# A change to a kernel

A Trainium2 kernel in raw Bass. Each change is traced through the code before it is run; then its result is given, and at the end why.

## The inputs

From the reference program:

~~~python
kernel_name = 'mk_vit_tower_cls_d1_tok_img256_3d28b0'
~~~

The reference program's inputs, by name, type and shape:

~~~text
x: float32 [2, 64, 64, 256]
cls_tok: float32 [1, 1, 256]
L0_tok_qkv_w: float32 [768, 256]
L0_tok_qkv_b: float32 [768]
L0_tok_proj_w: float32 [256, 256]
L0_tok_proj_b: float32 [256]
L0_attn_ke_w1: float32 [256, 256]
L0_attn_ke_b1: float32 [256]
L0_attn_ke_w2: float32 [256, 16]
L0_attn_ke_b2: float32 [16]
L0_attn_qe_w1: float32 [256, 256]
L0_attn_qe_b1: float32 [256]
L0_attn_qe_w2: float32 [256, 16]
L0_attn_qe_b2: float32 [16]
L0_attn_v_w: float32 [256, 256]
L0_attn_v_b: float32 [256]
L0_attn_out_ln_g: float32 [256]
L0_attn_out_ln_b: float32 [256]
L0_attn_out_w: float32 [256, 256]
L0_attn_out_b: float32 [256]
L0_attn_set_weights: float32 [4]
L0_attn_pos_weight: float32 []
L0_attn_gate_w1: float32 [256, 128]
L0_attn_gate_b1: float32 [128]
L0_attn_gate_w2: float32 [128, 1]
L0_attn_gate_b2: float32 [1]
L0_attn_lke_w1: float32 [256, 256]
L0_attn_lke_b1: float32 [256]
L0_attn_lke_w2: float32 [256, 16]
L0_attn_lke_b2: float32 [16]
L0_attn_surprise_scale: float32 []
L0_attn_surprise_bias: float32 []
L0_attn_resonance_scale: float32 []
L0_attn_resonance_threshold: float32 []
L0_attn_ltm_weight: float32 []
L0_attn_pos_freqs: float32 [16]
L0_attn_ltm_binding_mem: complex64 [16, 256]
L0_attn_ltm_count: float32 []
L0_ffn_attention_mask: float32 [8, 1, 1, 4096]
L0_ffn_wr: float32 [256, 1]
L0_ffn_br: float32 [1]
L0_ffn_w1: float32 [256, 1024]
L0_ffn_b1: float32 [1024]
L0_ffn_w2: float32 [1024, 256]
L0_ffn_b2: float32 [256]
~~~

## The kernel

This version passes the check below. Parts that the changes do not touch are left out, as marked.

~~~python
from contextlib import ExitStack
import numpy as np
import concourse.bass as bass
from concourse import mybir
ALU = mybir.AluOpType
ACT = mybir.ActivationFunctionType
AX_X = mybir.AxisListType.X
F32 = mybir.dt.float32
F32R = mybir.dt.float32r
BF16 = mybir.dt.bfloat16
I32 = mybir.dt.int32
P = 128
B, IMG, DIM = 2, 64, 256
KC = DIM // P
WIN, HEADS = 8, 8
HD = DIM // HEADS
WTOK = WIN * WIN
NPAIR = B * IMG * IMG // P
UNIT = 4
NUNIT = NPAIR // UNIT
UTOK = UNIT * P
TPB = IMG * IMG // P
# ... lines 23 to 26 left out
C_ID, C_TRI, C_STRICT, C_ONES = 0, P, 2 * P, 3 * P
# ... lines 28 to 39 left out
C_LOW = C_HIGH + COLS
C_BASE = C_LOW + COLS
NPLACE = C_BASE + B * PACK
def after(eng, sem, value):
    if not isinstance(value, int) or value > 0:
        eng.wait_ge(sem, value)
HI, LO = 0, 1
def high(ap):
    return ap.bitcast(F32)
def parts(f):
    return f(HI), f(LO)
def product(nc, out, lhs, rhs, start, stop):
    nc.tensor.matmul(out, lhs[HI], rhs[HI], start=start, stop=False)
    nc.tensor.matmul(out, lhs[HI], rhs[LO], start=False, stop=False)
    return nc.tensor.matmul(out, lhs[LO], rhs[HI], start=False, stop=stop)
def tokenizer(nc, g, a):
    with ExitStack() as ctx:
        sb = lambda name, shape, dt=F32: ctx.enter_context(nc.sbuf_tensor(name, shape, dt))
        sem = lambda name: ctx.enter_context(nc.semaphore(name))
        spare = g["V"]
        at = [0]
        def early(n, m):
            at[0] += n * m
            return spare[:, at[0] - n * m:at[0]].rearrange("p (k n) -> p k n", n=m)
        wqkv = early(KC, 3 * DIM)
        enc_w = [early(n, m) for n, m in ((KC, NHID * P), (KC, DIM), (NHID, NCOL))]
        wqkv_hl = sb("wqkv_hl", [P, 2, KC, 3 * DIM], F32R)
        wproj = sb("wproj", [P, KC, DIM])
        x_t, enc_hl = a["x_t"], (g["enc_w1"], g["enc_wv"], g["enc_w2"])
        xt = early(UNIT, KC * P).rearrange("p j (k n) -> p j k n", k=KC)
        xt_hl = sb("xt_hl", [P, 2, 2, KC, P], F32R)
        rope_c, rope_s, qk_rot = (early(1, 2 * DIM)[:, 0] for _ in range(3))
        q_t = sb("q_t", [P, KC, P])
        k_blk = early(KC, 8 * WTOK).rearrange("p k (w h n) -> p k w h n", w=2, h=4)
        v_half = early(UNIT, 2 * P).rearrange("p j (w n) -> p j w n", w=2)
        probs = sb("probs", [P, HEADS, WTOK])
        smax = sb("smax", [P, HEADS])
        ssum = sb("ssum", [P, HEADS])
        sinv = sb("sinv", [P, HEADS])
        p_t = sb("p_t", [P, 4, 2, WTOK])
        o_t = early(KC, UTOK)
        enc_loaded, enc_high = sem("enc_loaded"), sem("enc_high")
        w_loaded, w_high, w_split, x_high, x_split = sem("w_loaded"), sem("w_high"), sem("w_split"), sem("x_high"), sem("x_split")
        x_loaded = [sem(f"x_loaded{j}") for j in range(UNIT)]
        qk_ready, v_ready, tq_ready, sc_ready = sem("qk_ready"), sem("v_ready"), sem("tq_ready"), sem("sc_ready")
        pt_ready, av_ready, proj_ready = sem("pt_ready"), sem("av_ready"), sem("proj_ready")
        rope_done, rope_added, v_copied, qt_copied = sem("rope_done"), sem("rope_added"), sem("v_copied"), sem("qt_copied")
        kblk_done, max_done, sub_done, exp_done, sum_done = sem("kblk_done"), sem("max_done"), sem("sub_done"), sem("exp_done"), sem("sum_done")
        inv_done = sem("inv_done")
        p_ready, pt_copied, out0_copied, out1_copied = sem("p_ready"), sem("pt_copied"), sem("out0_copied"), sem("out1_copied")
        h_copied = sem("h_copied")
        ps_qk, ps_v, ps_tq, ps_sc, ps_pt, ps_av0, ps_av1, ps_proj = g["bank"]
        const, h, raw = g["const"], g["h"], g["raw"]
        ident = const[:, C_ID:C_ID + P]
        cos = const[:, C_COS:C_COS + HD]
        sin = const[:, C_SIN:C_SIN + HD]
        ones3, bias3 = g["ones3"], g["bias3"]
        LAST = NPAIR
        def live(s, lag):
            return not isinstance(s, int) or 0 <= s - lag < LAST
        def steps(eng, step):
            for s in range(2 * UNIT):
                step(s, s % UNIT, s // UNIT)
            with eng.Fori(2, NUNIT) as u:
                for j in range(UNIT):
                    step(u * UNIT + j, j, u)
            for s in range(LAST, LAST + 4):
                step(s, s % UNIT, NUNIT)
        def split_steps(eng, step):
            for s in range(UNIT):
                step(s, s, 0)
            with eng.Fori(1, NUNIT - 1) as u:
                for j in range(UNIT):
                    step(u * UNIT + j, j, u)
            for s in range(LAST - UNIT, LAST + 4):
                step(s, s % UNIT, s // UNIT)
        def next_x(s, j, u, split):
            if not isinstance(s, int) or s + 1 < LAST:
                split(s + 1, (j + 1) % UNIT, u + (j + 1) // UNIT)
        def o_rows(q, c, pair):
# ... lines 120 to 127 stand in the diff
                sp.dma_start(wqkv[:, :, :], a["qkv_w"].rearrange("(k p) n -> p k n", p=P)).then_inc(w_loaded, 16)
                sp.dma_start(wproj[:, :, :], a["proj_w"].rearrange("(k p) n -> p k n", p=P)).then_inc(w_loaded, 16)
                for j in range(UNIT):
                    sp.dma_start(xt[:, j, :, :], x_t[:, 0:1, j * P:(j + 1) * P]
                                 .rearrange("(k p) a n -> p k (a n)", p=P)).then_inc(x_loaded[j], 16)
                for w, name in zip(enc_w, ("enc_w1", "enc_wv", "enc_w2")):
                    sp.dma_start(w[:, :, :], a[name].rearrange("(k p) n -> p k n", p=P)).then_inc(enc_loaded, 16)
                with sp.Fori(1, NUNIT) as u:
                    for j in range(UNIT):
                        sp.wait_ge(x_split, u * UNIT + j - 3)
                        sp.dma_start(xt[:, j, :, :], x_t[:, bass.ds(u, 1), j * P:(j + 1) * P]
                                     .rearrange("(k p) a n -> p k (a n)", p=P)).then_inc(x_loaded[j], 16)
            @block.tensor
            def _(pe):
                pe.wait_ge(w_loaded, 32)
                pe.wait_ge(w_split, 1)
                def project(u, half):
                    if half:
                        pe.wait_ge(h_copied, (u - 1) * 2 + half)
                    for i in range(2):
                        po, tile = ps_proj[:, i * DIM:(i + 1) * DIM], 2 * half + i
                        for k in range(KC):
                            nc.tensor.matmul(po, o_t[:, k, tile * P:(tile + 1) * P], wproj[:, k, :], start=(k == 0), stop=False)
                        t = nc.tensor.matmul(po, ones3[:, :], bias3[:, 3 * DIM:4 * DIM], start=False, stop=True)
                    t.then_inc(proj_ready, 1)
                def step(s, j, u):
                    if live(s, 1):
                        pe.wait_ge(rope_added, s)
                        after(pe, kblk_done, s - 1)
                        for c in range(4):
                            t = nc.tensor.transpose(ps_tq[:, c * P:(c + 1) * P], qk_rot[:, c * P:(c + 1) * P], ident)
                        t.then_inc(tq_ready, 1)
                    if live(s, 0):
                        pe.wait_ge(x_split, s + 1)
                        after(pe, rope_done, s)
                        for k in range(KC):
# ... lines 164 to 184 stand in the diff
                        after(pe, sub_done, s - 1)
                        for w in range(2):
                            for c in range(KC):
                                t = nc.tensor.matmul(ps_sc[w * WTOK:(w + 1) * WTOK, :].rearrange("p (t c n) -> p t c n", t=4, c=KC)[:, :, c, :],
# ... lines 189 to 213 stand in the diff
                    if live(s, 1):
                        dve.wait_ge(tq_ready, s)
                        dve.wait_ge(qt_copied, s)
                        after(dve, sc_ready, s - 1)
                        for c in range(KC):
                            kt = ps_tq[:, (2 + c) * P:(3 + c) * P].rearrange("p (w n) -> p w n", w=2)
                            mask = const[:, C_HEAD:C_HEAD + 4]
                            t = nc.vector.tensor_tensor(k_blk[:, c, :, :, :], kt.unsqueeze(2).to_broadcast([P, 2, 4, WTOK]),
                                                        mask.unsqueeze(1).unsqueeze(3).to_broadcast([P, 2, 4, WTOK]), ALU.mult)
                        t.then_inc(kblk_done, 1)
                    if live(s, 0):
                        dve.wait_ge(qk_ready, s + 1)
                        after(dve, rope_added, s)
                        z = ps_qk[:, :].rearrange("p (a n) -> p a n", n=HD)
                        nc.vector.tensor_tensor(rope_c.rearrange("p (a n) -> p a n", n=HD), z,
                                                cos.unsqueeze(1).to_broadcast([P, 2 * HEADS, HD]), ALU.mult)
                        rs = rope_s.rearrange("p (a n) -> p a n", n=HD)
                        for e in range(2):
# ... lines 232 to 237 stand in the diff
                        nc.vector.tensor_reduce(smax[:, :], sc, AX_X, ALU.max).then_inc(max_done, 1)
                        dve.wait_ge(max_done, s)
# ... lines 240 to 255 stand in the diff
                        nc.vector.tensor_reduce(ssum[:, :], probs[:, :, :], AX_X, ALU.add).then_inc(sum_done, 1)
                        dve.wait_ge(sum_done, s)
                        after(dve, p_ready, s - 1)
                        nc.vector.reciprocal(sinv[:, :], ssum[:, :]).then_inc(inv_done, 1)
                steps(dve, step)
                for t in range(LAST + 4 - BEHIND, LAST):
                    statistics(t)
                nc.vector.bn_stats(raw[:, CLS * 6:NT * 6], h[:, CLS * DIM:NT * DIM])
            @block.gpsimd
            def _(pool):
                def low_x(s, j, u):
                    pool.wait_ge(x_high, s + 1)
                    nc.gpsimd.tensor_tensor(xt_hl[:, j % 2, LO], xt[:, j], high(xt_hl[:, j % 2, HI]), ALU.subtract).then_inc(x_split, 1)
                def step(s, j, u):
                    next_x(s, j, u, low_x)
                    if live(s, 0):
                        pool.wait_ge(rope_done, s + 1)
                        after(pool, tq_ready, s)
                        nc.gpsimd.tensor_tensor(qk_rot, rope_c, rope_s, ALU.add).then_inc(rope_added, 1)
                    if live(s, 1):
                        pool.wait_ge(inv_done, s)
                        nc.gpsimd.tensor_tensor(probs[:, :, :], probs[:, :, :], sinv[:, :].unsqueeze(2).to_broadcast([P, HEADS, WTOK]),
                                                ALU.mult).then_inc(p_ready, 1)
                low_x(0, 0, 0)
                split_steps(pool, step)
                for i in range(len(enc_w)):
                    pool.wait_ge(enc_high, i + 1)
                    nc.gpsimd.tensor_tensor(enc_hl[i][:, LO], enc_w[i][:, :, :], high(enc_hl[i][:, HI]), ALU.subtract)
            @block.scalar
            def _(act):
                act.wait_ge(w_loaded, 32)
                nc.scalar.activation(wqkv_hl[:, HI], wqkv[:, :, :], ACT.Copy).then_inc(w_high, 1)
                def move_h(u, half):
                    act.wait_ge(proj_ready, (u - 1) * 2 + half + 1)
                    nc.scalar.activation(h[:, bass.ds(((u - 1) * 2 + half) * 2 * DIM, 2 * DIM)], ps_proj[:, :], ACT.Copy).then_inc(h_copied, 1)
                def high_x(s, j, u):
                    act.wait_ge(x_loaded[j], u * 16 + 16)
                    after(act, v_ready, s - 1)
                    nc.scalar.activation(xt_hl[:, j % 2, HI], xt[:, j], ACT.Copy).then_inc(x_high, 1)
                def step(s, j, u):
                    next_x(s, j, u, high_x)
                    if live(s, 1):
# ... lines 298 to 303 stand in the diff
                        for c in range(KC):
                            for w in range(2):
# ... lines 306 to 313 stand in the diff
                        nc.scalar.activation(p_t[:, :, :, :], ps_pt[:, :].rearrange("p (c w n) -> p c w n", c=4, w=2), ACT.Copy).then_inc(pt_copied, 1)
# ... lines 315 to 329 stand in the diff
                            nc.scalar.activation(part[:, HI], w, ACT.Copy).then_inc(enc_high, 1)
                high_x(0, 0, 0)
                split_steps(act, step)
NHID = 7
PLANES, SETS = 16, 4
JOINT = PLANES // SETS
NPH = 2 * (JOINT + PLANES) + PLANES
COL_K, COL_Q, COL_L, COL_G = 0, JOINT + PLANES, 2 * (JOINT + PLANES), NPH
NCOL = NPH + 1
KF = 2 * (JOINT + PLANES)
PF = 2 * PLANES
LT = P - PF
MAGIC = 1.5 * 2.0 ** 23
PI = float(np.float32(np.pi))
def normaliser(nc, g, block_name):
    with ExitStack() as ctx:
        sb = lambda name, shape, dt=F32: ctx.enter_context(nc.sbuf_tensor(name + block_name, shape, dt))
        sem = lambda name: ctx.enter_context(nc.semaphore(name + block_name))
        raw, mean, rstd = g["raw"], g["mean"], g["rstd"]
        view = raw[:, :].rearrange("p (t f) -> p t f", f=6)
        dif, var = sb("dif", [P, NT]), sb("var", [P, NT])
        step_done, var_ready, std_ready = sem("ln_step_done"), sem("var_ready"), sem("std_ready")
        with nc.Block() as block:
            @block.vector
            def _(dve):
                nc.vector.tensor_tensor(mean[:, :], view[:, :, 1], view[:, :, 4], ALU.add)
                nc.vector.tensor_tensor(dif[:, :], view[:, :, 1], view[:, :, 4], ALU.subtract)
                nc.vector.tensor_tensor(var[:, :], view[:, :, 2], view[:, :, 5], ALU.add).then_inc(step_done, 1)
                dve.wait_ge(step_done, 1)
                nc.vector.tensor_scalar(mean[:, :], mean[:, :], 0.5, None, ALU.mult)
                nc.vector.tensor_tensor(dif[:, :], dif[:, :], dif[:, :], ALU.mult)
                nc.vector.tensor_scalar(var[:, :], var[:, :], 1.0 / DIM, EPS, ALU.mult, ALU.add).then_inc(step_done, 1)
                dve.wait_ge(step_done, 2)
                nc.vector.scalar_tensor_tensor(out=var[:, :], in0=dif[:, :], scalar=0.25, in1=var[:, :],
                                               op0=ALU.mult, op1=ALU.add).then_inc(var_ready, 1)
                dve.wait_ge(std_ready, 1)
                nc.vector.reciprocal(rstd[:, :], var[:, :])
            @block.scalar
            def _(act):
                act.wait_ge(var_ready, 1)
                nc.scalar.activation(var[:, :], var[:, :], ACT.Sqrt).then_inc(std_ready, 1)
def encoders(nc, g, a):
    with ExitStack() as ctx:
        sb = lambda name, shape, dt=F32: ctx.enter_context(nc.sbuf_tensor(name, shape, dt))
        sem = lambda name: ctx.enter_context(nc.semaphore(name))
        EU, RING, BUF = 2, 4, 3
        SPLIT = NHID - 1
        UNITS, ETOK = NPAIR // EU, EU * P
        w1, wv, w2 = g["enc_w1"], g["enc_wv"], g["enc_w2"]
        b1 = sb("enc_b1", [P, NHID])
        b2 = sb("enc_b2", [NCOL, 2])
        xn = sb("xn", [P, EU, DIM])
        xn_t = sb("xn_t", [P, 2, KC, ETOK], F32R)
        hid = sb("hid", [P, BUF, ETOK])
        hid_hl = sb("hid_hl", [P, 2, SPLIT, ETOK], F32R)
        ph_t = sb("ph_t", [P, ETOK])
        b_loaded, b2_ready = sem("enc_b_loaded"), sem("b2_ready")
        xn_ready, xt_ready, xt_high, xt_split = sem("xn_ready"), sem("xt_ready"), sem("xt_high"), sem("xt_split")
        hid_ready, gelu_done, hid_high, hid_split = sem("hid_ready"), sem("gelu_done"), sem("hid_high"), sem("hid_split")
        v_ready, v_copied = sem("ev_ready"), sem("ev_copied")
        l2_begun = sem("l2_begun")
        l2_ready, tanh_done, pht_ready, ph_copied = sem("l2_ready"), sem("tanh_done"), sem("pht_ready"), sem("ph_copied")
        ps_t, ps_v, ps_l2, ps_ph = g["bank"][0:4]
        ring = g["bank"][4:8]
        h, V, th, mean, rstd, ident = g["h"], g["V"], g["th"], g["mean"], g["rstd"], g["const"][:, C_ID:C_ID + P]
        ones3, bias3 = g["ones3"], g["bias3"]
        is_cls = lambda u: isinstance(u, int) and u == UNITS
        first = lambda u: isinstance(u, int) and u == 0
        tiles = lambda u: 1 if is_cls(u) else EU
        def tokens(u, ap):
            return ap[:, :].rearrange("p (k n) -> p k n", k=KC)[:, :, 0:tiles(u) * P]
        def order(eng, unit):
            unit(0)
            with eng.Fori(1, UNITS - 1) as u:
                unit(u)
            unit(UNITS - 1)
            unit(UNITS)
        with nc.Block() as block:
            @block.sync
            def _(sp):
                for dst, src in ((b1[:, :], a["enc_b1"]), (b2[:, :], a["enc_b2"])):
                    sp.dma_start(dst, src).then_inc(b_loaded, 16)
            @block.vector
            def _(dve):
# ... lines 414 to 436 left out
                def unit(u):
# ... lines 438 to 452 left out
                    nc.vector.tensor_copy(V[:, bass.ds(u * EU * DIM, n)], ps_v[:, 0:n]).then_inc(v_copied, 1)
# ... lines 454 to 456 left out
            def _(act):
                def high_xt(u):
# ... lines 459 to 461 left out
                    nc.scalar.activation(xn_t[:, HI, :, 0:n], tokens(u, ps_t), ACT.Copy).then_inc(xt_high, 1)
                def high_hid(u, c):
# ... lines 464 to 467 left out
                    nc.scalar.activation(hid_hl[:, HI, c % SPLIT, 0:n], hid[:, c % BUF, 0:n], ACT.Copy).then_inc(hid_high, 1)
# ... lines 469 to 495 left out
            def _(pe):
                def turn(u):
                    pe.wait_ge(xn_ready, u + 1)
                    after(pe, xt_split, u)
                    for k in range(KC):
                        for i in range(tiles(u)):
                            t = nc.tensor.transpose(ps_t[:, (k * EU + i) * P:(k * EU + i + 1) * P], xn[:, i, k * P:(k + 1) * P], ident)
                    t.then_inc(xt_ready, 1)
                def turn_phases(u):
                    pe.wait_ge(tanh_done, u + 1)
                    after(pe, ph_copied, u)
                    for i in range(tiles(u)):
                        t = nc.tensor.transpose(ps_ph[:, i * P:(i + 1) * P], ph_t[:, i * P:(i + 1) * P], ident)
                    t.then_inc(pht_ready, 1)
                def unit(u):
# ... lines 511 to 530 left out
                    after(pe, v_copied, u)
# ... lines 532 to 550 left out
def prologue(nc, g, a):
    with ExitStack() as ctx:
        sb = lambda name, shape, dt=F32: ctx.enter_context(nc.sbuf_tensor(name, shape, dt))
        sem = lambda name: ctx.enter_context(nc.semaphore(name))
# ... lines 555 to 660 left out
def phasors(nc, g):
    with ExitStack() as ctx:
        sb = lambda name, shape, dt=F32: ctx.enter_context(nc.sbuf_tensor(name, shape, dt))
        sem = lambda name: ctx.enter_context(nc.semaphore(name))
# ... lines 665 to 677 left out
        with nc.Block() as block:
            @block.vector
            def _(dve):
# ... lines 681 to 689 left out
                for q, c in enumerate((COL_K, COL_Q)):
# ... lines 691 to 696 left out
                for q, c in enumerate((COL_K, COL_Q)):
# ... lines 698 to 708 left out
                half = 2 * JOINT * TPB
                for b in range(B):
                    n = V.tensor_tensor_scan(tot[:, b * half:(b + 1) * half], const[:, C_SEG:C_SEG + half],
                                             ps_tot[:, b * half:(b + 1) * half], 0.0, ALU.mult, ALU.add)
# ... lines 713 to 743 left out
            def _(act):
# ... lines 745 to 749 left out
                nc.scalar.activation(g["jcls"][:, :].rearrange("p (c f) -> p c f", c=2), trig[:, CLS, :, 0:JOINT], ACT.Copy).then_inc(trig_ready, 1)
# ... lines 751 to 757 left out
            def _(pe):
                pe.wait_ge(trig_ready, 2)
                for b in range(B):
                    for c in range(2):
                        keys = trig[:, b * TPB:(b + 1) * TPB, c, COL_K:COL_K + JOINT].rearrange("p t f -> p f t")
                        at = (b * 2 + c) * JOINT * TPB
                        for dst, col in ((ps_pre, C_STRICT), (ps_tot, C_ONES)):
                            n = nc.tensor.matmul(dst[:, at:at + JOINT * TPB], const[:, col:col + P], keys, start=True, stop=True)
                n.then_inc(sums_ready, 1)
def retrieval(nc, g, a):
    with ExitStack() as ctx:
        sb = lambda name, shape, dt=F32: ctx.enter_context(nc.sbuf_tensor(name, shape, dt))
        sem = lambda name: ctx.enter_context(nc.semaphore(name))
        kq, st, post, trig, V, h, raw = g["kq"], g["st"], g["post"], g["trig"], g["V"], g["h"], g["raw"]
        wg, gg, sc, const, wout, ones3, bias3 = g["wg"], g["gg"], g["sc"], g["const"], g["wout"], g["ones3"], g["bias3"]
        ident = const[:, C_ID:C_ID + P]
# ... lines 774 to 800 left out
        def live(s, lag, n):
            return not isinstance(s, int) or 0 <= s - lag < n
        def two_before(no, t):
            return no if isinstance(t, int) and t == 0 else no - 1
        with nc.Block() as block:
# ... lines 806 to 818 left out
            def _(pool):
                def wide(column):
                    return column.unsqueeze(2).to_broadcast([P, 2, KF // 2])
                def step(n0, t0, s, n, b, q):
                    if live(s, 0, n):
# ... lines 824 to 826 left out
                        if isinstance(s, int) and s == 0:
# ... lines 828 to 830 left out
                        elif not (isinstance(s, int) and s < 3):
# ... lines 832 to 843 left out
            def _(pe):
                def step(n0, t0, s, n, b, q):
                    m = q % 2
                    if live(s, 0, n):
# ... lines 848 to 850 left out
                        nc.tensor.transpose(ps_kq[:, 0:P], kq[:, q, 0, :], ident)
                        nc.tensor.transpose(ps_kq[:, P:2 * P], kq[:, q, 1, :], ident).then_inc(kqt_ready, 1)
                    if b is not None and isinstance(s, int) and s == 2:
# ... lines 854 to 857 left out
                    if live(s, 2, n):
# ... lines 859 to 870 left out
                    if live(s, 1, n):
# ... lines 872 to 875 left out
                    if live(s, 3, n):
# ... lines 877 to 879 left out
                        for k in range(KC):
                            x = nc.tensor.transpose(ps_yt[:, k * P:(k + 1) * P], y[:, 1 - m, k * P:(k + 1) * P], ident)
                        x.then_inc(yt_ready, 1)
                    if live(s, 4, n):
# ... lines 884 to 891 left out
            def _(act):
                def step(n0, t0, s, n, b, q):
                    m = q % 2
                    if b is not None and isinstance(s, int) and s == 2:
                        act.wait_ge(state_ready, b * STATES + 1)
                        nc.scalar.activation(st[0:LT, 0, :], ps_state[0:LT, 0:DIM], ACT.Copy).then_inc(state_copied, 1)
                    if live(s, 0, n):
# ... lines 899 to 901 left out
                        nc.scalar.activation(kq_t[:, m, :, :], ps_kq[:, 0:2 * P].rearrange("p (c n) -> p c n", c=2), ACT.Copy).then_inc(kqt_copied, 1)
                    if live(s, 2, n):
                        no, t = n0 + s - 2, s - 2
                        if b is not None:
                            act.wait_ge(state_ready, b * STATES + t + 2)
                            nc.scalar.activation(st[0:LT, 1 - m, :], ps_state[0:LT, 0:DIM], ACT.Copy).then_inc(state_copied, 1)
# ... lines 908 to 910 left out
                    if live(s, 3, n):
# ... lines 912 to 914 left out
                        nc.scalar.activation(y_t[:, 1 - m, :, :], ps_yt[:, 0:DIM].rearrange("p (k n) -> p k n", k=KC), ACT.Copy).then_inc(yt_copied, 1)
                order(act, step)
            @block.vector
            def _(dve):
# ... lines 919 to 928 left out
                def step(n0, t0, s, n, b, q):
                    behind = live(s, 4, n) and not (isinstance(s, int) and s == 4)
# ... lines 931 to 935 left out
                    def normalise():
                        if live(s, 3, n):
# ... lines 938 to 942 left out
                    if live(s, 1, n):
                        normalise()
                    if live(s, 2, n):
# ... lines 946 to 950 left out
                    if live(s, 1, n):
# ... lines 952 to 954 left out
                        mask = ident if b is None else const[:, C_TRI:C_TRI + P]
# ... lines 956 to 960 left out
                    if live(s, 2, n):
# ... lines 962 to 964 left out
                    if live(s, 4, n):
# ... lines 966 to 969 left out
                    if live(s, 2, n):
# ... lines 971 to 973 left out
                    if live(s, 4, n):
# ... lines 975 to 977 left out
                        if isinstance(s, int) and s == n + 3:
# ... lines 979 to 986 left out
def router(nc, g, a, out):
    with ExitStack() as ctx:
        sb = lambda name, shape, dt=F32: ctx.enter_context(nc.sbuf_tensor(name, shape, dt))
        sem = lambda name: ctx.enter_context(nc.semaphore(name))
# ... lines 991 to 1018 left out
        with nc.Block() as block:
            @block.sync
            def _(sp):
# ... lines 1022 to 1034 left out
                sp.wait_ge(base_ready, NUNIT + 1)
                for b in range(B):
                    sp.dma_start(rows[b * SEQ:b * SEQ + 1, :], h[0:1, CLS * DIM:NT * DIM]).then_inc(base_stored, 16)
            def two_at_a_time(eng, unit):
                unit(0, 0)
                unit(1, 1)
                with eng.Fori(1, NUNIT // 2) as r:
                    unit(r * 2, 0)
                    unit(r * 2 + 1, 1)
                unit(NUNIT, 0)
            @block.scalar
            def _(act):
                act.wait_ge(w_loaded, 3 * 16)
                for name in ("ffn_w1", "ffn_w2"):
                    nc.scalar.activation(g[name + "_hl"][:, HI], g[name][:, :, :], ACT.Copy).then_inc(w_high, 1)
                def normalise(u, m):
                    after(act, base_ready, u - 1)
                    for i in range(1 if isinstance(u, int) and u == NUNIT else UNIT):
# ... lines 1053 to 1059 left out
            def _(pool):
                for i, name in enumerate(("ffn_w1", "ffn_w2")):
                    pool.wait_ge(w_high, i + 1)
                    nc.gpsimd.tensor_tensor(g[name + "_hl"][:, LO], g[name][:, :, :], high(g[name + "_hl"][:, HI]), ALU.subtract)
                def add(u, m):
                    n = 1 if isinstance(u, int) and u == NUNIT else UNIT
# ... lines 1066 to 1071 left out
            def _(dve):
# ... lines 1073 to 1143 left out
                for b in range(B):
                    for e, c in enumerate((C_HIGH, C_LOW)):
# ... lines 1146 to 1175 left out
def feed_forward(nc, g, a, out):
    with ExitStack() as ctx:
        sb = lambda name, shape, dt=F32: ctx.enter_context(nc.sbuf_tensor(name, shape, dt))
        sem = lambda name: ctx.enter_context(nc.semaphore(name))
# ... lines 1180 to 1198 left out
        idx, ident = g["idx"], g["const"][:, C_ID:C_ID + P]
# ... lines 1200 to 1202 left out
        first = lambda u: isinstance(u, int) and u == 0
        exists = lambda u: not isinstance(u, int) or u < UNITS
# ... lines 1205 to 1212 left out
        def dmas(u, m):
            return 16 * UNIT * ((u - m) // 2) if isinstance(u, int) else (u - m) * (16 * UNIT // 2)
        with nc.Block() as block:
# ... lines 1216 to 1250 left out
            def _(dve):
# ... lines 1252 to 1279 left out
                def low_xt(u):
                    dve.wait_ge(xt_high, u + 1)
                    for k, src in enumerate((ps_t0, ps_t1)):
# ... lines 1283 to 1317 left out
            def _(act):
# ... lines 1319 to 1321 left out
                def high_xt(u):
                    act.wait_ge(xt_ready, u + 1)
                    after(act, hid_ready, u * FC)
                    for k, src in enumerate((ps_t0, ps_t1)):
                        t = nc.scalar.activation(xn_t[:, HI, k, :], src[:, :], ACT.Copy)
                    t.then_inc(xt_high, 1)
                def high_hid(u, c):
                    act.wait_ge(gelu_done, u * FC + c + 1)
                    nc.scalar.activation(hid_hl[:, HI, c, :], hid[:, c % RING, :], ACT.Copy).then_inc(hid_high, 1)
# ... lines 1331 to 1352 left out
            def _(pe):
                def turn(u):
                    pe.wait_ge(xn_ready, u + 1)
                    after(pe, xt_split, u)
                    for k, dst in enumerate((ps_t0, ps_t1)):
                        for i in range(UNIT):
                            t = nc.tensor.transpose(dst[:, i * P:(i + 1) * P], xn[:, i, k * P:(k + 1) * P], ident)
# ... lines 1360 to 1385 left out
def constants():
# ... lines 1387 to 1392 left out
    half = HD // 2
    inv_freq = (1.0 / 10000.0 ** (np.arange(0, half, 2, dtype=np.float32) / half)).astype(np.float32)
    row, col = (p % WTOK) // WIN, p % WIN
# ... lines 1396 to 1464 left out
def kernel(**inputs):
# ... lines 1466 to 1481 left out
    arrays = {
# ... lines 1483 to 1485 left out
        "x_t": i["x"].reshape(B, IMG // w, w, IMG // w, w, DIM).transpose(5, 0, 1, 3, 2, 4).reshape(DIM, NUNIT, UTOK),
# ... lines 1487 to 1514 left out
~~~

## The check

Each version is built for the chip and then run in the instruction-level simulator with its race detector on. The run must end, and the outputs must be finite and agree with the reference within bounds. A version can fail by a data race, a semaphore race, a deadlock, NaN or inf, wrong values, a read of memory that it has not written, or a refusal by the build. The simulator fills memory that was never written with NaN and refuses most reads of bytes that still belong to an earlier tile. The race detector takes semaphore waits and drains, with what follows from them, as order. Queue order serves between TensorE's matmuls and transposes, except in the row-tile case below; on another engine it does not order a compute instruction's write after an earlier compute instruction's read, whatever the distance. It also counts as data races, when nothing orders them, two engines on one PSUM bank and 32-partition quadrant, reads included; two matmuls from different row tiles of one tiling mode into one bank and quadrant; and two Pool instructions in which different Q7 cores both read or both write the same 16 partitions, the cores being counted from each operand's start partition. A wait on an engine's compute instruction covers its earlier compute instructions. Most reads of SBUF or PSUM bytes last written under another tensor's name are refused, padding included.

## Change 1, to the kernel above

~~~diff
--- before.py
+++ after.py
@@ -120,8 +120,8 @@
             return o_t[q * HD:(q + 1) * HD, c, :].rearrange("p (r w n) -> p w r n", r=WIN, w=WIN)[:, 2 * pair:2 * pair + 2]
         def o_head(ps, q):
             return ps[q * HD:(q + 1) * HD, :].rearrange("p (w h r n) -> p w h r n", w=2, h=4, r=WIN)[:, :, q]
-        def unit_done(s, j):
-            return j == 2 and (not isinstance(s, int) or s >= UNIT)
+        def unit_done(s, j, half):
+            return j == 2 + half and (not isinstance(s, int) or s >= UNIT)
         with nc.Block() as block:
             @block.sync
             def _(sp):
@@ -164,21 +164,25 @@
                             product(nc, ps_qk[:, :], parts(lambda c: xt_hl[:, j % 2, c, k, :]),
                                     parts(lambda c: wqkv_hl[:, c, k, 0:2 * DIM]), k == 0, False)
                         nc.tensor.matmul(ps_qk[:, :], ones3[:, :], bias3[:, 0:2 * DIM], start=False, stop=True).then_inc(qk_ready, 1)
+                    if unit_done(s, j, 1):
+                        project(u, 1)
+                    if live(s, 3):
+                        pe.wait_ge(pt_copied, s - 2)
+                        pe.wait_ge(v_copied, s - 2)
+                        after(pe, out0_copied, s - 3)
+                        after(pe, out1_copied, s - 3)
+                        for c, dst in enumerate((ps_av0, ps_av1)):
+                            for w in range(2):
+                                t = nc.tensor.matmul(dst[:, w * 256:(w + 1) * 256],
+                                                     v_half[c * WTOK:(c + 1) * WTOK, (j - 3) % UNIT, w, :],
+                                                     p_t[c * WTOK:(c + 1) * WTOK, :, w, :], start=True, stop=True)
+                        t.then_inc(av_ready, 1)
+                    if live(s, 0):
                         after(pe, v_copied, s)
                         for k in range(KC):
                             product(nc, ps_v[:, 0:DIM], parts(lambda c: xt_hl[:, j % 2, c, k, :]),
                                     parts(lambda c: wqkv_hl[:, c, k, 2 * DIM:3 * DIM]), k == 0, False)
                         nc.tensor.matmul(ps_v[:, 0:DIM], ones3[:, :], bias3[:, 2 * DIM:3 * DIM], start=False, stop=True).then_inc(v_ready, 1)
-                    if unit_done(s, j):
-                        pe.wait_ge(out0_copied, (u - 1) * UNIT + UNIT)
-                        pe.wait_ge(out1_copied, (u - 1) * UNIT + UNIT)
-                        project(u, 0)
-                    if live(s, 2):
-                        pe.wait_ge(p_ready, s - 1)
-                        after(pe, pt_copied, s - 2)
-                        for c in range(4):
-                            t = nc.tensor.transpose(ps_pt[:, c * P:(c + 1) * P], probs[:, 2 * c:2 * c + 2, :], ident)
-                        t.then_inc(pt_ready, 1)
                     if live(s, 1):
                         pe.wait_ge(qt_copied, s)
                         pe.wait_ge(kblk_done, s)
@@ -189,25 +193,22 @@
                                                      q_t[:, c, w * WTOK:(w + 1) * WTOK],
                                                      k_blk[:, c, w, :, :], start=True, stop=True)
                         t.then_inc(sc_ready, 1)
-                    if unit_done(s, j):
-                        project(u, 1)
                     if live(s, 2):
-                        pe.wait_ge(pt_copied, s - 1)
-                        pe.wait_ge(v_copied, s - 1)
-                        after(pe, out0_copied, s - 2)
-                        after(pe, out1_copied, s - 2)
-                        for c, dst in enumerate((ps_av0, ps_av1)):
-                            for w in range(2):
-                                t = nc.tensor.matmul(dst[:, w * 256:(w + 1) * 256],
-                                                     v_half[c * WTOK:(c + 1) * WTOK, (j - 2) % UNIT, w, :],
-                                                     p_t[c * WTOK:(c + 1) * WTOK, :, w, :], start=True, stop=True)
-                        t.then_inc(av_ready, 1)
+                        pe.wait_ge(p_ready, s - 1)
+                        after(pe, pt_copied, s - 2)
+                        for c in range(4):
+                            t = nc.tensor.transpose(ps_pt[:, c * P:(c + 1) * P], probs[:, 2 * c:2 * c + 2, :], ident)
+                        t.then_inc(pt_ready, 1)
+                    if unit_done(s, j, 0):
+                        pe.wait_ge(out0_copied, (u - 1) * UNIT + UNIT)
+                        pe.wait_ge(out1_copied, (u - 1) * UNIT + UNIT)
+                        project(u, 0)
                 steps(pe, step)
             @block.vector
             def _(dve):
                 dve.wait_ge(w_high, 1)
                 nc.vector.tensor_tensor(wqkv_hl[:, LO], wqkv[:, :, :], high(wqkv_hl[:, HI]), ALU.subtract).then_inc(w_split, 1)
-                BEHIND = 2 * UNIT - 1
+                BEHIND = 2 * UNIT
                 def statistics(t):
                     nc.vector.bn_stats(raw[:, bass.ds(t * 6, 6)], h[:, bass.ds(t * DIM, DIM)])
                 def step(s, j, u):
@@ -232,6 +233,13 @@
                             t = nc.vector.tensor_tensor(rs[:, :, e::2], z[:, :, 1 - e::2],
                                                         sin[:, e::2].unsqueeze(1).to_broadcast([P, 2 * HEADS, HD // 2]), ALU.mult)
                         t.then_inc(rope_done, 1)
+                    if live(s, 3):
+                        dve.wait_ge(av_ready, s - 2)
+                        for q in range(4):
+                            t = nc.vector.tensor_copy(
+                                o_rows(q, 0, (j - 3) % UNIT),
+                                o_head(ps_av0, q))
+                        t.then_inc(out0_copied, 1)
                     if live(s, 1):
                         dve.wait_ge(sc_ready, s)
                         sc = ps_sc[:, :].rearrange("p (h n) -> p h n", h=HEADS)
@@ -240,16 +248,9 @@
                         after(dve, pt_ready, s - 1)
                         nc.vector.tensor_tensor(probs[:, :, :], sc, smax[:, :].unsqueeze(2).to_broadcast([P, HEADS, WTOK]),
                                                 ALU.subtract).then_inc(sub_done, 1)
-                    if live(s, 2):
-                        dve.wait_ge(av_ready, s - 1)
-                        for q in range(4):
-                            t = nc.vector.tensor_copy(
-                                o_rows(q, 0, (j - 2) % UNIT),
-                                o_head(ps_av0, q))
-                        t.then_inc(out0_copied, 1)
                     if not isinstance(s, int) or s >= BEHIND:
                         if j == BEHIND % UNIT:
-                            dve.wait_ge(h_copied, u * 2)
+                            dve.wait_ge(h_copied, (u - 1) * 2)
                         statistics(s - BEHIND)
                     if live(s, 1):
                         dve.wait_ge(exp_done, s)
@@ -298,6 +299,15 @@
                         act.wait_ge(tq_ready, s)
                         after(act, sc_ready, s - 1)
                         nc.scalar.activation(q_t[:, :, :], ps_tq[:, 0:2 * P].rearrange("p (k n) -> p k n", k=KC), ACT.Copy).then_inc(qt_copied, 1)
+                    if unit_done(s, j, 1):
+                        move_h(u, 1)
+                    if live(s, 3):
+                        act.wait_ge(av_ready, s - 2)
+                        for q in range(4):
+                            t = nc.scalar.activation(
+                                o_rows(q, 1, (j - 3) % UNIT),
+                                o_head(ps_av1, q), ACT.Copy)
+                        t.then_inc(out1_copied, 1)
                     if live(s, 0):
                         act.wait_ge(v_ready, s + 1)
                         after(act, av_ready, s - 3)
@@ -306,8 +316,6 @@
                                 t = nc.scalar.activation(v_half[c * WTOK:(c + 1) * WTOK, j, w, :],
                                                          ps_v[w * WTOK:(w + 1) * WTOK, c * P:(c + 1) * P], ACT.Copy)
                         t.then_inc(v_copied, 1)
-                    if unit_done(s, j):
-                        move_h(u, 0)
                     if live(s, 2):
                         act.wait_ge(pt_ready, s - 1)
                         after(act, av_ready, s - 2)
@@ -315,15 +323,8 @@
                     if live(s, 1):
                         act.wait_ge(sub_done, s)
                         nc.scalar.activation(probs[:, :, :], probs[:, :, :], ACT.Exp, scale=SCALE).then_inc(exp_done, 1)
-                    if unit_done(s, j):
-                        move_h(u, 1)
-                    if live(s, 2):
-                        act.wait_ge(av_ready, s - 1)
-                        for q in range(4):
-                            t = nc.scalar.activation(
-                                o_rows(q, 1, (j - 2) % UNIT),
-                                o_head(ps_av1, q), ACT.Copy)
-                        t.then_inc(out1_copied, 1)
+                    if unit_done(s, j, 0):
+                        move_h(u, 0)
                     if isinstance(s, int) and s == UNIT - 1:
                         act.wait_ge(enc_loaded, len(enc_w) * 16)
                         for part, w in zip(enc_hl, enc_w):
~~~

### Trace

1. Hunks in order.
- `unit_done(s, j, half)`: true at j = 2 + half, so half 1 moves to j = 3.
- PE step: `project(u, 1)` goes after QK. AV goes from lag 2 to lag 3 and ahead of V (`ps_av0`, `ps_av1`, `v_half`, `p_t`). The `ps_pt` transposes go after the scores, and `project(u, 0)` goes last.
- DVE: `BEHIND` goes from 7 to 8. The out0 copy goes to lag 3, ahead of the maximum. The `h_copied` wait goes from `u * 2` to `(u - 1) * 2`.
- ACT: `move_h(u, 1)` and the out1 copy (lag 3) go before the V copy, and `move_h(u, 0)` goes after exp.

2. Constants: NPAIR = 2*64*64/128 = 64, so LAST = 64 and NUNIT = 16. `steps` runs s = 0..7, then u = 2..15 (s = 8..63), then s = 64..67 with u = 16. `split_steps` runs 0..3, 4..59, 60..67. With lag 3, pair 63 falls at s = 66, inside both tails. Symbolic steps begin at s = 4 on ACT, where lag 3 is live, so `live` returning True is right there.

3. Are `v_half` slots safe at lag 3? ACT writes slot j at step s under `after(act, av_ready, s - 3)`. At s = 8, slot 0 held pair 4, whose AV raises `av_ready` to 5, and the wait is for 5. AV at s = 7 reads slot (3 - 3) % 4 = 0, pair 4. PE waits `v_copied >= s - 2` = 5, which covers pairs 0..4. Four slots suffice.

4. Is `p_t` safe as a single buffer? At s = 7, AV of pair 4 waits `pt_copied >= 5`, i.e. pairs 0..4 copied. ACT's copy of pair 5 at s = 7 waits `av_ready >= s - 2` = 5, so it follows that AV. `ps_pt` for pair 5 is written after `pt_copied >= 5`. This closes.

5. Are the AV banks safe? AV of pair 4 waits `out0_copied` and `out1_copied >= s - 3` = 4, so pairs 0..3 have left both banks. The two row tiles c = 0 and c = 1 write different banks, `ps_av0` and `ps_av1`. The copies wait `av_ready >= s - 2`, the just-issued AV. No engine meets another on the bank.

6. Does out0/out1 of the next unit overwrite `o_t` while `project(u, 1)` reads it? `o_rows` picks windows across all rows r, so pair 4 (slot 0) touches every token tile. At s = 7 PE issues `project(1, 1)` and then AV of pair 4. DVE and ACT wait `av_ready >= 5`, and a wait on a PE instruction covers earlier ones. `project(1, 0)` sat at the end of s = 6, earlier still. Closed by `av_ready`.

7. `project(1, 0)` at s = 6 waits `out0_copied` and `out1_copied >= 4`: pairs 0..3, the last copied at s = 6. At s = 66, u = 16, the value is 64, reached with pair 63 in that step. For `ps_proj`, half 1 waits `h_copied >= (u - 1) * 2 + 1`. Half 0 of the next unit has no `h_copied` wait, but its `out1_copied` wait comes from ACT copies issued after `move_h(u, 1)`, which covers it.

8. Deadlock? Step s orders are:
- PE: tq, QK, [proj 1], AV, V, scores, pt, [proj 0].
- ACT: high_x, q copy, [move 1], out1, V copy, pt copy, exp, [move 0].
- DVE: kblk, rope, out0, max, sub, stats, sum.

At s = 7 `project(1, 1)` waits `h_copied` 1 from ACT at the end of s = 6, which waits `proj_ready` 1 from PE at the end of s = 6. ACT's earlier exp at s = 6 waits `sub_done` 6. DVE's sub needs `sc_ready` 6 and `pt_ready` 5, both issued by PE before `project(1, 0)`. `p_ready >= s - 1` is met by Pool's step s - 1. ACT's `move_h(1, 1)` needs `proj_ready` 2, issued on PE right after QK, which depends on none of ACT's later work in that step. No cycle.

9. Now `probs`, with the transposes after the scores. At s = 6 PE transposes pair 4 after `p_ready >= 5`. DVE's sub of pair 5 waits `after(dve, pt_ready, s - 1)` = 5, so it follows that transpose. The scores only touch `ps_sc` under `sub_done >= s - 1`. Closes.

10. Statistics within the loop. `if j == BEHIND % UNIT` is now j == 0. At s = 8, u = 2, the wait is `h_copied >= 2`. `move_h(1, 0)` and `move_h(1, 1)` write h tiles 0..1 and 2..3 and give 2. Steps 8..11 read tiles 0..3, covered. At u = 9: wait 16, tiles 28..31, written by `move_h(8, *)`, counts 15 and 16. At u = 16, s = 64: wait 30, tiles 56..59 at s = 64..67, written by `move_h(15, *)`, counts 29 and 30. The loop is covered.

11. What of the leftover tiles? After `steps(dve, step)` comes `for t in range(LAST + 4 - BEHIND, LAST): statistics(t)`, which is now range(60, 64). Tiles 60 and 61 are written by `move_h(16, 0)` at ACT s = 66, and tiles 62 and 63 by `move_h(16, 1)` at s = 67; `h_copied` reaches 31 and 32. With BEHIND = 7, the last in-loop wait came at s = 67 with j = 3, u = 16, value 32, which covered the leftover 61..63. Now the last `h_copied` wait DVE takes is 30, and no wait stands between `steps` and the `for` loop.

12. Could another wait cover it? DVE's final ones: s = 66 has `av_ready >= 64`; s = 67 has lags 0, 1 and 3 all dead (67 - 3 = 64 is not below 64) and j = 3, so no wait at all. `av_ready` 64 is raised at PE s = 66 before `project(16, 0)`, which itself waits for DVE's `out0_copied` 64. So both `move_h(16, *)` happen after DVE's out0 copy, and nothing brings their completion back to DVE. The reads of `h[:, 60*DIM : 64*DIM]` are unordered against ACT's writes.

13. Timing of that race: after out0, DVE has only `bn_stats` of tiles 58 and 59 to do before tile 60. ACT still needs six matmuls of `project(16, 0)` and then the copy. The read can well come first, and the bytes might then be unwritten. Whether another part of the kernel writes those `h` tiles earlier is in left-out lines. The missing order stands on every schedule either way.

14. Weighing. Slots, banks, `o_t` reuse and wait cycles close. One fault remains: `statistics(60..63)` on DVE against `move_h(16, 0)` and `move_h(16, 1)` on ACT over the same SBUF bytes of `h`, with the last DVE wait at 30 where 32 is needed. A possible NaN or unwritten read follows from it, but the unordered pair is certain. The forecast is a data race in `h`.

Verdict before the run: it fails with a data race (chance of passing: 3 in 100).

### Result

The version read memory that it had not written, or went out of bounds.

~~~text
RuntimeError: Attempt to read data for sbuf tensor h (id: 7) accessed memory that's uninitialized
~~~

## Trying a fix

Steps 11 and 12 found this fault: the refused read of `h` is `statistics(60)` onwards in the leftover loop, reached with `h_copied` awaited only to 30. A repair needs one wait for `2 * NUNIT` = 32 after `steps(dve, step)`; in-loop waits already suffice.

~~~diff
--- before.py
+++ after.py
@@ -260,4 +260,5 @@
                         nc.vector.reciprocal(sinv[:, :], ssum[:, :]).then_inc(inv_done, 1)
                 steps(dve, step)
+                dve.wait_ge(h_copied, 2 * NUNIT)
                 for t in range(LAST + 4 - BEHIND, LAST):
                     statistics(t)
~~~

`move_h` runs twice for each u from 1 to 16, so 32 is reached exactly, and the wait orders all four leftover reads after ACT's writes. ACT's last moves need no later DVE work, so no cycle should form. The remaining risk is a second fault that the refused read hid, in a bank or in the shifted lag; the printed waits appear to close those, so a pass is likely. Chance of passing: 93 in 100.

The patched version passed the check.

The run confirms that the single wait for 32 clears the refused read and that no second fault lay behind it in this check; the patched version was not run on a chip. The patch cures the fault and keeps the whole change. Tiles 60 and 61, which need only 31, and the closing `bn_stats` of `CLS` also wait for 32, as they did before the change.

## Why change 1 failed

The deciding rule is the check's refusal to read memory that was never written. In the kernel before the change, `dve.wait_ge(h_copied, u * 2)` fell at s = 67 with u = 16, so the loop's own last wait also protected the leftover tiles.

The missing order is real on a chip too: the Trainium skill's architecture overview says engines run in parallel and synchronize only through semaphores. `raw` could then take statistics of stale bytes (not run on a chip).

The trace in hindsight. Steps 11 and 12 reached the cause, and the patched version passes with the one wait that they found missing. Step 14 went wrong by ranking: it put the unordered pair first because it was certain on every schedule, and treated the unwritten read as a mere possibility.

Step 13 already held the contrary evidence. It set the two `bn_stats` left to DVE against the six matmuls and the copy still ahead of ACT's result, which places the read of tile 60 likely before its first write, and the check refuses a read of unwritten memory. Step 13 left open whether something else had filled those tiles; the message shows that some read bytes of `h` had not been written. The likely order of the two accesses should have led to a forecast of an unwritten read rather than a data race.

The slots of `v_half`, the single `p_t`, the banks and the loop's `h_copied` values, recounted in steps 3, 4, 5 and 10, hold.

To carry over. When a change alters the lag of a consumer loop or moves its waits, recompute the last wait it takes and compare it with the count needed by the leftover iterations after the loop. If a wait is missing and the work left to each side makes it likely that the reader comes before the first write of those bytes, forecast a read of unwritten memory rather than a race.
